# A change to a kernel

A Trainium2 kernel in Tile. Each change is traced through the code before it is run; then its result is given, and at the end why.

## The inputs

From the reference program:

~~~python
kernel_name = 'mk_gnn_resnorm_d4_gnn_r16_f1b5cd'
~~~

The reference program's inputs, by name, type and shape:

~~~text
x: float32 [6250, 160]
src: int32 [100000]
dst: int32 [100000]
edge_attr_16: float32 [100000, 16]
edge_attr_3: float32 [100000, 3]
edge_attr_4: float32 [100000, 4]
edge_attr_64: float32 [100000, 64]
node_vec1: float32 [6250, 1]
L0_gnn_gamma_s: float32 [64]
L0_gnn_beta_s: float32 [64]
L0_gnn_gamma_v: float32 [32]
L0_gnn_Ws_src: float32 [64, 64]
L0_gnn_Wv_src: float32 [32, 32]
L0_gnn_Ws_dst: float32 [64, 64]
L0_gnn_Wv_dst: float32 [32, 32]
L0_gnn_W_rbf: float32 [16, 224]
L0_gnn_W_alpha: float32 [96, 64]
L0_gnn_alpha_dot: float32 [1, 4, 16]
L0_gnn_Ws_val: float32 [96, 64]
L0_gnn_Wv_val: float32 [128, 32]
L0_gnn_Wg: float32 [64, 32]
L0_gnn_w2_ss: float32 [64]
L0_gnn_w2_sv: float32 [64]
L0_gnn_w2_vs: float32 [32]
L0_gnn_w2_vv0: float32 [32]
L0_gnn_w2_vv1: float32 [32]
L0_gnn_Ws_vlin: float32 [96, 64]
L0_gnn_Wv_vlin: float32 [128, 32]
L0_gnn_Wps: float32 [64, 64]
L0_gnn_Wpv: float32 [32, 32]
L1_gnn_W_skip0: float32 [64, 96]
L1_gnn_W_skip1: float32 [32, 32]
L1_gnn_W_nl0: float32 [64, 64]
L1_gnn_W_nl1: float32 [32, 32]
L1_gnn_W_fc1: float32 [64, 64]
L1_gnn_W_fc2: float32 [64, 224]
L1_gnn_W_out_s: float32 [96, 96]
L1_gnn_W_out_v: float32 [128, 32]
L2_gnn_Wfc1: float32 [16, 64]
L2_gnn_Wfc2: float32 [64, 192]
L2_gnn_Wsc0: float32 [64, 64]
L2_gnn_Wsc1: float32 [32, 32]
L2_gnn_Wl1_0: float32 [64, 64]
L2_gnn_Wl1_1: float32 [32, 32]
L2_gnn_Wl2_s: float32 [96, 64]
L2_gnn_Wl2_v: float32 [96, 32]
L2_gnn_Wa: float32 [96, 1]
L3_gnn_lin1_ws: float32 [64, 64]
L3_gnn_lin1_wv: float32 [32, 32]
L3_gnn_fc_w1: float32 [64, 64]
L3_gnn_fc_w2: float32 [64, 224]
L3_gnn_sc_ws: float32 [64, 96]
L3_gnn_sc_wv: float32 [32, 32]
L3_gnn_lin2_ws: float32 [96, 96]
L3_gnn_lin2_wv: float32 [128, 32]
~~~

## The kernel

This version passes the check below. Parts that the changes do not touch are left out, as marked.

~~~python
import math
from contextlib import ExitStack
import concourse.bass as bass
import concourse.tile as tile
from concourse import mybir
from concourse._compat import with_exitstack
from concourse.bass import ds
from concourse.masks import make_identity
F32 = mybir.dt.float32
I32 = mybir.dt.int32
AF = mybir.ActivationFunctionType
ALU = mybir.AluOpType
AX = mybir.AxisListType
PSUM = bass.MemoryType.PSUM
DRAM = bass.MemoryType.DRAM
P = 128
CH = 56
JB = 7
S, V = 64, 32
F = S + 3 * V
EPS = 1e-5
NEG = -1.0e30
GR = 8
WN = 64
WC = 3
WM = 32
HW = 42
FAR = 1.0e6
R2, R3 = 1.0 / math.sqrt(2.0), 1.0 / math.sqrt(3.0)
def bc(ap, axis, n):
    ap = ap.unsqueeze(axis)
    shape = list(ap.shape)
    shape[axis] = n
    return ap.to_broadcast(shape)
@with_exitstack
def kernel_body(ctx: ExitStack, tc: tile.TileContext, t: dict, out: bass.AP):
    nc = tc.nc
    vec, act, pe, pool = nc.vector, nc.scalar, nc.tensor, nc.gpsimd
    NP = t["x"].shape[0]
    J = NP // P
    NB = J // JB
# ... lines 42 to 49 stand in the diff
    NBLK = -(-(NP + WN) // WN)
    NW0 = -(-NCH // WC)
    NBLK0 = NP // WM
    const = ctx.enter_context(tc.tile_pool(name="const", bufs=1))
    dram = ctx.enter_context(tc.tile_pool(name="dram", bufs=1, space=DRAM))
    ident = const.tile([P, P], F32, name="ident")
    make_identity(nc, ident)
    before = const.tile([P, P], F32, name="before")
# ... lines 58 to 63 left out
        base=0,
# ... lines 65 to 71 left out
    ones = const.tile([P, 1], F32, name="ones")
# ... lines 73 to 77 left out
    def load(pool_, src, rows, cols, name):
        w = pool_.tile([rows, cols], F32, name=name)
        nc.sync.dma_start(w, src)
        return w
# ... lines 82 to 86 left out
    def load_diag(pool_, src, name, scale=1.0):
# ... lines 88 to 95 left out
    def load_rows(pool_, src, n, name):
        w = pool_.tile([P, n], F32, name=name)
        nc.sync.dma_start(w, src.rearrange("(o n) -> o n", o=1).to_broadcast([P, n]))
        return w
# ... lines 100 to 112 stand in the diff
    }
    with tc.tile_pool(name="prep", bufs=1) as prep:
        n = NIT * CH
# ... lines 116 to 123 left out
        sh = prep.tile([P, n, 4], F32, name="sh")
# ... lines 125 to 152 left out
        with tc.tile_pool(name="prep_ps", bufs=2, space=PSUM) as ps, tc.tile_pool(name="prep_sb", bufs=3) as sb:
            for c in range(0, NCH, 32):
                m = min(32, NCH - c)
                pt = ps.tile([P, P], F32, name="pt")
                pe.transpose(pt[0 : 4 * m, :], y4[:, c : c + m, :].rearrange("p c i -> p (c i)"), ident)
# ... lines 158 to 167 stand in the diff
    win0G = const.tile([WM, NW0], I32, name="win0G")
    win0F = const.tile([P, NW0], F32, name="win0F")
    win0S = const.tile([P, NW0], I32, name="win0S")
    lane0 = const.tile([P, 1], F32, name="lane0")
    head = const.tile([P, 1], F32, name="head")
    with tc.tile_pool(name="win", bufs=1) as sb, tc.tile_pool(name="winp", bufs=1, space=PSUM) as ps:
# ... lines 174 to 184 left out
        one = sb.tile([1, P], F32, name="one")
        vec.memset(one, 1.0)
        first = sb.tile([1, NW], F32, name="first")
        vec.tensor_copy(first, d[0:1, :].rearrange("p (w c) -> p w c", c=GR // 2)[:, :, 0])
        pb = ps.tile([P, NW], F32, name="pb")
# ... lines 190 to 196 stand in the diff
            vec.tensor_scalar(winF[q, :], pair[q, :, h], lane[q, :], None, ALU.add)
        vec.tensor_copy(winX, winF)
        r = sb.tile([P, NCH], F32, name="r")
        vec.tensor_sub(
            r.rearrange("p (w c) -> p w c", c=GR // 2), d.rearrange("p (w c) -> p w c", c=GR // 2), bc(base, 2, GR // 2)
# ... lines 202 to 213 left out
        pe.matmul(pn, s, ones, start=True, stop=True)
# ... lines 215 to 217 left out
        b0 = sb.tile([1, NW0], F32, name="b0")
# ... lines 219 to 221 left out
        K = tab_n[0]
        vec.memset(hi[0][:, 0:K], -FAR)
        vec.tensor_copy(hi[0][:, K:], b0[:, 0 : NW0 - K])
        step, i = K, 0
# ... lines 226 to 243 left out
        nb = sb.tile([P, NW0], F32, name="nb")
# ... lines 245 to 248 left out
        far = sb.tile([P, NW0], F32, name="far")
        vec.tensor_scalar(far, bd, -FAR, None, ALU.mult)
        vec.tensor_add(win0F, nb, far)
        row = sb.tile([P, NW0], F32, name="row")
# ... lines 253 to 258 left out
        for q in range(WC):
# ... lines 260 to 267 left out
            vec.tensor_tensor(a[:, q:NCH:WC], bq, bd[:, 0:m], ALU.max)
        vec.tensor_scalar(r, d, float(NP - 1), None, ALU.is_lt)
        vec.tensor_mul(a, a, r)
# ... lines 271 to 276 stand in the diff
            pe.transpose(pt[0:m, :], d[:, c : c + m], ident)
            dt = sb.tile([P, P], F32, name="dt")
            vec.tensor_copy(dt[0:m, :], pt[0:m, :])
            nc.sync.dma_start(late0[c : c + m, :], dt[0:m, :])
        vec.tensor_reduce(s, a, AX.X, ALU.max)
        pe.matmul(pn, s, ones, start=True, stop=True)
# ... lines 283 to 300 left out
        pt = ps.tile([P, 4, P], F32, name="pt", bufs=3)
        pe.transpose(pt[0:S, 0, :], x[:, j, 0:S], ident)
        pe.transpose(pt[0 : 3 * V, 1, :], x[:, j, S:F], ident)
        xt = sb.tile([P, 2, P], F32, name="xt")
# ... lines 305 to 324 left out
        ft = sb.tile([P, 2, JB, F], F32, name="ft")
        for j in range(JB):
            xt = transposed(sb, ps, xn, j)
            po = ps.tile([P, 2, F], F32, name="po")
# ... lines 329 to 334 left out
    def pre(sb, ps, l, w, b, by_node):
# ... lines 336 to 338 left out
        ft = sb.tile([P, JB, F], F32, name="ft1")
        sk = sb.tile([P, JB, 192], F32, name="sk")
        for j in range(JB):
            xt = transposed(sb, ps, x, j)
            po = ps.tile([P, 512], F32, name="po")
# ... lines 344 to 351 left out
            else:
                act.copy(ft[:, j, :], po[:, 0:F])
                act.copy(sk[:, j, 0:sw], po[:, F : F + sw])
        s = slice(b * JB, (b + 1) * JB)
        nc.sync.dma_start(node_rows(feat[l + 1][0:NP, :])[:, s, :], ft)
# ... lines 357 to 395 stand in the diff
        tb = tables_of(sb, 0, b).rearrange("p k j (h w) -> p k (j h) w", h=4)
        mx = sb.tile([P, JB * 4], F32, name="mx")
        vec.tensor_reduce(mx, tb[:, :, :, 41].rearrange("p k m -> p m k"), AX.X, ALU.max)
        sc = sb.tile([P, K, JB * 4], F32, name="sc")
# ... lines 400 to 417 left out
            po = ps.tile([P, 512], F32, name="po")
# ... lines 419 to 424 left out
        o, _ = summed(sb, ps, l, w, b)
# ... lines 426 to 456 left out
    def products(sb, f, w, sh, y, tp, G, cross=True):
        fs, fv = f[:, :, 0:S], f[:, :, S:F].rearrange("p g (i c) -> p g i c", i=3)
        vb = tp[:, :, (96 if cross else 97) :].rearrange("p g (i c) -> p g i c", i=3)
        def ws(lo, n):
            return w[:, :, lo : lo + n]
        def wv(lo):
            return bc(w[:, :, lo : lo + V], 2, 3)
        if w is None:
            vec.tensor_mul(tp[:, :, 0:S], fs, y.to_broadcast([P, G, S]))
            vec.tensor_mul(vb[:, :, :, S : S + V], fv, bc(y.to_broadcast([P, G, V]), 2, 3))
            ts = fs
        else:
            u = f
            if y is not None:
                u = sb.tile([P, G, F], F32, name="u_y0", bufs=1)
                vec.tensor_mul(u, f, y.to_broadcast([P, G, F]))
            vec.tensor_mul(tp[:, :, 0:S], u[:, :, 0:S], ws(0, S))
            uv = u[:, :, S:F].rearrange("p g (i c) -> p g i c", i=3)
            vec.tensor_mul(vb[:, :, :, S : S + V], uv, wv(128))
            ts = sb.tile([P, G, S], F32, name="u_ts", bufs=1)
            vec.tensor_mul(ts, fs, ws(S, S))
        vec.tensor_mul(vb[:, :, :, 0:S], bc(ts, 2, 3), bc(sh[:, :, 0:3], 3, S))
        d = sb.tile([P, G, 3, V], F32, name="u_d", bufs=1)
        vec.tensor_mul(d, fv, bc(sh[:, :, 0:3], 3, V))
        vec.tensor_add(d[:, :, 0, :], d[:, :, 0, :], d[:, :, 1, :])
        if w is None:
            vec.tensor_add(tp[:, :, S:96], d[:, :, 0, :], d[:, :, 2, :])
        else:
            vec.tensor_add(d[:, :, 0, :], d[:, :, 0, :], d[:, :, 2, :])
            vec.tensor_mul(tp[:, :, S:96], d[:, :, 0, :], ws(160, V))
        if not cross:
            return
        if w is not None:
            q = sb.tile([P, G, 3, V], F32, name="u_q", bufs=1)
            vec.tensor_mul(q, fv, wv(192))
        else:
            q = fv
        e = sb.tile([P, G, 3, V], F32, name="u_e", bufs=1)
        vec.tensor_mul(d[:, :, 0:2, :], q[:, :, 1:3, :], bc(sh[:, :, 2:4], 3, V))
        vec.tensor_mul(d[:, :, 2, :], q[:, :, 0, :], bc(sh[:, :, 1], 2, V))
        vec.tensor_mul(e[:, :, 0, :], q[:, :, 2, :], bc(sh[:, :, 1], 2, V))
        vec.tensor_mul(e[:, :, 1:3, :], q[:, :, 0:2, :], bc(sh[:, :, 2:4], 3, V))
        vec.tensor_sub(vb[:, :, :, 96:128], d, e)
    def gather(o, table, idx):
        pool.indirect_dma_start(
            out=o,
            out_offset=None,
            in_=table,
            in_offset=bass.IndirectOffsetOnAxis(ap=idx, axis=0),
        )
# ... lines 507 to 509 left out
        same = sb.tile([P, GR, P], F32, name="same")
        vec.tensor_tensor(same, r, bc(idx, 2, P), ALU.is_equal)
        return same
    def scatter_rows(sb, same, idx_f, scat, g, G):
        m = sb.tile([P, G, P], F32, name="earlier", bufs=1)
        vec.tensor_mul(m, same, bc(before, 1, G))
        k = sb.tile([P, G], F32, name="n_earlier", bufs=1)
        vec.tensor_reduce(k, m, AX.X, ALU.add)
        vec.tensor_scalar(k, k, 0.0, None, ALU.is_equal)
        s = slice(g * G, (g + 1) * G)
        r = sb.tile([P, G], F32, name="row", bufs=1)
# ... lines 521 to 614 stand in the diff
        e = sb.tile([P, H * P], F32, name="e", bufs=3)
        for h in range(2):
            nc.sync.dma_start(e[h * S : (h + 1) * S, :], e_at(h))
        same = same_rows(sb, srow, src)
# ... lines 619 to 629 left out
            on = sb.tile([P, H, 2, WN], F32, name="on")
# ... lines 631 to 633 left out
            pt = ps.tile([P, 512], F32, name="ph", bufs=1)
# ... lines 635 to 637 left out
        ph = ps.tile([P, H * P], F32, name="ph", bufs=1)
        pe.matmul(ph, w["w1"], e, start=True, stop=True)
        hid = sb.tile([P, H * P], F32, name="hid")
# ... lines 641 to 654 left out
        for c in range(GR):
            pa = ps.tile([P, 480], F32, name="pa", bufs=2)
# ... lines 657 to 659 left out
            pool.indirect_dma_start(
                out=tabs[1][(g * GR + c) % K][:, :],
                out_offset=bass.IndirectOffsetOnAxis(ap=scat[:, c : c + 1], axis=0),
                in_=o,
# ... lines 664 to 711 stand in the diff
            ai = sb.tile([P, 1], I32, name="ai")
            vec.tensor_copy(ai, at)
            vec.tensor_scalar(at, at, float(WN), None, ALU.add)
# ... lines 715 to 726 stand in the diff
    def crossed(o, x, n, eng):
        b = x.rearrange("p c i (j k) -> p c (i j) k", k=V)
        for k, (p, q) in enumerate(((7, 5), (2, 6), (3, 1))):
            eng.tensor_tensor(o[:, 0:n, k, 96:P], b[:, 0:n, p, :], b[:, 0:n, q, :], ALU.subtract)
    class Window0:
        def __init__(self, w, sb, ps, n, yr, at, gi, y, rows, ids, node_idx, dst, tps):
            self.w, self.sb, self.ps, self.n = w, sb, ps, n
            self.yr, self.at = yr, at
            self.gi, self.y, self.ids, self.node_idx, self.dst = gi, y, ids, node_idx, dst
            self.rows, self.tps = rows, tps
        def load(self):
            sb, n = self.sb, self.n
            self.f = sb.tile([P, WC, F], F32, name="f", bufs=5)
            self.fw = sb.tile([WM, F], F32, name="fw", bufs=5)
            for c in range(n):
                yield gather(self.f[:, c, :], feat[0][:, :], self.gi[:, c : c + 1])
            gather(self.fw, feat[1][:, :], self.node_idx)
            self.dn = sb.tile([P, WC * P], self.dst.dtype, name="dn", bufs=3)
            nc.sync.dma_start(self.dn[:, 0 : n * P], self.dst.to_broadcast([P, n * P]))
        def masks(self):
            sb, e = self.sb, self.n * P
            self.on = sb.tile([P, WC * P], F32, name="on", bufs=3)
# ... lines 749 to 753 left out
            self.row = sb.tile([P, HW], F32, name="row", bufs=10)
# ... lines 755 to 758 left out
        def weights(self):
            n, w = self.n, self.w
            self.wy = self.ps.tile([P, 4, 512], F32, name="wy", bufs=1)
            half, c0 = self.at
            for c in range(n):
                for i in range(4):
                    q = slice(i * 32, (i + 1) * 32)
                    pe.matmul(
                        self.wy[:, i, c * F : (c + 1) * F],
                        self.yr[q, (c0 + c) * P : (c0 + c + 1) * P],
                        w["rbf"][q, half, :],
                        start=True,
                        stop=True,
                    )
# ... lines 773 to 780 left out
            x = self.sb.tile([P, WC, 3, 3 * V], F32, name="x1", bufs=2)
# ... lines 782 to 792 left out
            x = self.sb.tile([P, WC, 3, 3 * V], F32, name="x2", bufs=2)
# ... lines 794 to 808 left out
            self.xt[c] = self.sb.tile([P, 4, P], F32, name="xt", bufs=3)
# ... lines 810 to 832 left out
            self.sc = sb.tile([P, WC, 4], F32, name="sc", bufs=2)
# ... lines 834 to 865 left out
        def sums(self, c):
            if c == 0:
                self.pa = self.ps.tile([P, 481], F32, name="m", bufs=1)
            pe.matmul(self.pa, self.p[:, c * P : (c + 1) * P], self.m2[:, c, 0:481], start=c == 0, stop=c == self.n - 1)
            if c == self.n - 1:
                self.a = self.sb.tile([P, 481], F32, name="a", bufs=4)
                act.copy(self.a, self.pa)
# ... lines 873 to 902 left out
        def write(self, table):
            pool.indirect_dma_start(
                out=table[:, :],
                out_offset=bass.IndirectOffsetOnAxis(ap=self.rows, axis=0),
                in_=self.row,
                in_offset=None,
            )
# ... lines 910 to 925 left out
    def edge_loop0(w, res):
        with tc.tile_pool(name="sb0", bufs=1) as sb, tc.tile_pool(name="ps0", bufs=1, space=PSUM) as ps:
            def rotating(name, k, first):
                ts = [sb.tile([P, WC, 512], F32, name=f"{name}{i}") for i in range(k)]
                for x in ts:
                    vec.memset(x[:, :, 480:512], 0.0)
                    if first:
                        vec.memset(x[:, :, 480:481], first)
# ... lines 934 to 945 stand in the diff
                    return lambda *_: iter(())
            ws, yr = [], None
            with tc.manual_schedule():
                for s in range(NW0 + 10):
                    def at(lag):
# ... lines 951 to 1014 left out
            si = io.tile([P, CH], I32, name="si")
# ... lines 1016 to 1026 left out
            gi = sb.tile([WM, 1], I32, name="gi")
            vec.tensor_copy(gi, at_[0:WM, :])
            ri = sb.tile([P, 1], I32, name="ri")
# ... lines 1030 to 1077 left out
    def resident(wp):
        si = wp.tile([P, NIT, CH], I32, name="r_src")
        nc.sync.dma_start(si, t["src_col"].rearrange("(a p) c -> p a c", p=P))
        sf = wp.tile([P, NCH], F32, name="r_srcf")
        vec.tensor_copy(sf, si.rearrange("p a c -> p (a c)"))
        di = wp.tile([P, NIT, CH], I32, name="r_dst")
# ... lines 1084 to 1098 stand in the diff
        vec.tensor_copy(y5[:, :, 4:5], y5[:, :, 0:1])
        return {
            "src": si.rearrange("p a c -> p (a c)"),
            "srcf": sf,
            "rel": rel,
            "y": y5,
        }
# ... lines 1106 to 1113 stand in the diff
                "beta_s": load_rows(wp, t["L0_gnn_beta_s"], S, "beta_s"),
                "s": [load(wp, t["L0_gnn_Ws_src"], S, S, "ws_src"), load(wp, t["L0_gnn_Ws_dst"], S, S, "ws_dst")],
# ... lines 1116 to 1145 left out
            pt = ps.tile([P, 4, P], F32, name="pt", bufs=3)
# ... lines 1147 to 1149 left out
            po = ps.tile([P, 2, F], F32, name="po")
# ... lines 1151 to 1163 left out
            vec.tensor_scalar(cs[S:96, :], cs[S:96, :], R3, None, ALU.mult)
            vec.tensor_scalar(cv[96:P, :], cv[96:P, :], R2, None, ALU.mult)
            vec.tensor_scalar(ls, ls, cs, 0.5, ALU.mult, ALU.mult)
            vec.tensor_scalar(lv, lv, cv, 0.5, ALU.mult, ALU.mult)
# ... lines 1168 to 1174 stand in the diff
        w1, w2 = {1: ("W_fc1", "W_fc2"), 2: ("Wfc1", "Wfc2"), 3: ("fc_w1", "fc_w2")}[l]
        nin, wn = (16, 192) if l == 2 else (64, 224)
        a = wp.tile([2 * nin, P], F32, name="w1")
        vec.memset(a, 0.0)
        b = wp.tile([P, wn], F32, name="w2")
# ... lines 1180 to 1192 stand in the diff
            os = load_scaled(wp, t[n + "W_out_s"], 96, 96, "os", 1.0 / 32.0)
            ov = load_scaled(wp, t[n + "W_out_v"], P, V, "ov", 1.0 / 32.0)
            return [(0, 96, os, 0, True, True)] + [(96 + i * P, P, ov, 96 + i * V, True, True) for i in range(3)]
# ... lines 1196 to 1199 left out
        rows = 448 if l == 2 else 640
# ... lines 1201 to 1203 left out
        def put(row, src, lo, scale=None):
# ... lines 1205 to 1217 left out
        def vectors(row, a, b, i, sign=1.0):
            put(row, wv[a:b, :], vat + i * V, None if sign == 1.0 else sign)
        scalars(0, 0, S)
# ... lines 1221 to 1237 stand in the diff
    def node_weights(wp, l):
        s8, s32 = 0.125, 1.0 / math.sqrt(32.0)
        fs, fv, ks, kv, a, b = {
# ... lines 1241 to 1250 left out
    for l in (1, 2, 3):
        with tc.tile_pool(name=f"w{l}", bufs=1) as wp:
            with tc.tile_pool(name=f"nodes{l}", bufs=2) as sb, tc.tile_pool(
                name=f"nodes{l}p", bufs=2, space=PSUM
            ) as ps:
# ... lines 1256 to 1267 left out
                for b in range(NB):
                    if l == 1:
                        post0(sb, ps, w0, b)
                    elif l == 2:
                        post_gated(sb, ps, 1, wo, b)
# ... lines 1273 to 1279 stand in the diff
        wo = out_weights(wp, 3)
        for b in range(NB):
            post_gated(sb, ps, 3, wo, b)
            s = slice(b * JB, (b + 1) * JB)
# ... lines 1284 to 1303 left out
    def padded(a, rows, value=0):
# ... lines 1305 to 1335 left out
    res = np.empty((n, F), got.dtype)
    res[:, order] = got[:n]
    return res
~~~

## The check

Each version is built for the chip and then run in the instruction-level simulator with its race detector on. The run must end, and the outputs must be finite and agree with the reference within bounds. A version can fail by a data race, a semaphore race, a deadlock, NaN or inf, wrong values, a read of memory that it has not written, or a refusal by the build. The simulator fills memory that was never written with NaN and refuses most reads of bytes that still belong to an earlier tile. Tile gives a tile its slot at its first write; tiles of one tag take their slots in the order in which the code first writes them, while other ready work may be reordered; a deadlock over slots is found when the kernel is built.

## Change 1, to the kernel above

~~~diff
--- before.py
+++ after.py
@@ -42,8 +42,7 @@
     E = t["src_row"].shape[1]
     NIT = E // (P * CH)
     TRASH = NP
-    ZR = -(-(NP + P) // (NIT * P))
-    NROWS = NIT * ZR * P
+    NROWS = NP + P
     NCH = NIT * CH
     NG = NCH // GR
     NW = 2 * NG
@@ -100,13 +99,14 @@
     late = dram.tile([NIT * P, CH], F32, name="late")
     sh_l1 = dram.tile([NIT * P, CH * 4], F32, name="sh_l1")
     late0 = dram.tile([NCH, P], F32, name="late0")
+    late0e = dram.tile([NIT * P, CH], F32, name="late0e")
     y_rows = dram.tile([NCH * 4, P], F32, name="y_rows")
     feat = [dram.tile([NROWS if i in (1, 2) else NP, F], F32, name=f"feat{i}") for i in range(5)]
     skip_w = {1: 192, 2: 160, 3: 192}
     skip = {l: dram.tile([NP, w], F32, name=f"skip{l}") for l, w in skip_w.items()}
     tab_n = {0: 2, 1: 3, 2: 2, 3: 2}
-    tab_w = {0: HW, 1: 480, 2: 449, 3: 640}
-    tab_r = {0: 4 * (NP + P), 1: NROWS, 2: NROWS, 3: NROWS}
+    tab_w = {0: HW, 1: 480, 2: 161, 3: 160}
+    tab_r = {0: 4 * (NP + P), 1: NROWS, 2: 4 * (NP + P), 3: 4 * (NP + P)}
     tabs = {
         l: [dram.tile([tab_r[l], tab_w[l]], F32, name=f"tab{l}_{k}") for k in range(tab_n[l])]
         for l in range(4)
@@ -158,10 +158,11 @@
                 yt = sb.tile([P, P], F32, name="yt")
                 act.copy(yt[0 : 4 * m, :], pt[0 : 4 * m, :])
                 nc.sync.dma_start(y_rows[4 * c : 4 * (c + m), :], yt[0 : 4 * m, :])
-    winS = const.tile([WN, NW], I32, name="winS")
     winX = const.tile([P, NG], I32, name="winX")
     winF = const.tile([P, NG], F32, name="winF")
     iota_n = const.tile([P, WN], F32, name="iota_n")
+    zeros = const.tile([P, 2560], F32, name="zeros")
+    vec.memset(zeros, 0.0)
     lane = const.tile([P, 1], F32, name="lane")
     todo = const.tile([1, 1], I32, name="todo")
     todo0 = const.tile([1, 1], I32, name="todo0")
@@ -190,7 +191,6 @@
         pe.matmul(pb, one, first, start=True, stop=True)
         base = sb.tile([P, NW], F32, name="base")
         vec.tensor_copy(base, pb)
-        vec.tensor_scalar(winS, base[0:WN, :], lane[0:WN, :], None, ALU.add)
         pair = base.rearrange("p (g h) -> p g h", h=2)
         for h in range(2):
             q = slice(h * WN, (h + 1) * WN)
@@ -271,6 +271,7 @@
         vec.tensor_scalar(d, d, FAR, None, ALU.add)
         vec.tensor_mul(d, d, a)
         vec.tensor_scalar(d, d, -FAR, None, ALU.add)
+        nc.sync.dma_start(late0e.rearrange("(a p) c -> p a c", p=P), d.rearrange("p (a c) -> p a c", a=NIT))
         for c in range(0, NCH, P):
             m = min(P, NCH - c)
             pt = ps.tile([P, P], F32, name="pt")
@@ -357,39 +358,48 @@
         nc.sync.dma_start(node_rows(skip[l])[:, s, :], sk[:, :, 0:sw])
     def tables_of(sb, l, b):
         k = tab_n[l]
-        w = tab_w[l] if l else 4 * HW
-        tb = sb.tile([P, k, JB, w], F32, name="tb", bufs=2 if l == 0 else 1)
+        h = 1 if l == 1 else 4
+        tb = sb.tile([P, k, JB, h * tab_w[l]], F32, name="tb", bufs=2 if l == 0 else 1)
         for i in range(k):
-            view = tabs[l][i][0 : NP if l else 4 * NP, :].rearrange("(p j) w -> p j w" if l else "(p j h) w -> p j (h w)", p=P, j=J)
+            view = tabs[l][i][0 : h * NP, :].rearrange("(p j h) w -> p j (h w)", p=P, j=J)
             eng = nc.sync if i % 2 else nc.scalar
             eng.dma_start(tb[:, i], view[:, b * JB : (b + 1) * JB, :])
         return tb
     def summed(sb, ps, l, w, b):
         tb = tables_of(sb, l, b)
-        for i in range(1, tab_n[l]):
-            vec.tensor_add(tb[:, 0], tb[:, 0], tb[:, i])
+        if l == 2:
+            x = sb.tile([P, JB, 449], F32, name="x2")
+            a, c = (tb[:, i].rearrange("p j (h w) -> p j h w", h=4) for i in range(2))
+            vec.tensor_add(x[:, :, 0:160], a[:, :, 0, 0:160], c[:, :, 0, 0:160])
+            vec.tensor_add(x[:, :, 448], a[:, :, 0, 160], c[:, :, 0, 160])
+            q = x[:, :, 160:448].rearrange("p j (h w) -> p j h w", h=3)
+            vec.tensor_add(q, a[:, :, 1:4, 0:96], c[:, :, 1:4, 0:96])
+        else:
+            for i in range(1, tab_n[l]):
+                vec.tensor_add(tb[:, 0], tb[:, 0], tb[:, i])
+            x = tb[:, 0]
         o = sb.tile([P, JB, 192], F32, name="sums")
         for j in range(JB):
             po = ps.tile([P, 512], F32, name="po")
-            xs, n = [], 0
+            xs_, n = [], 0
             for k in range(0, len(w), 4):
                 part = w[k : k + 4]
                 pt = ps.tile([P, 4, P], F32, name="pt", bufs=3)
                 for q, (lo, m, *_) in enumerate(part):
-                    pe.transpose(pt[0:m, q, :], tb[:, 0, j, lo : lo + m], ident)
+                    pe.transpose(pt[0:m, q, :], x[:, j, lo : lo + m], ident)
                 xt = sb.tile([P, 4, P], F32, name=f"st{k}")
                 if all(m == P for _, m, *_ in part):
                     act.copy(xt[:, 0 : len(part), :], pt[:, 0 : len(part), :])
                 else:
                     for q, (lo, m, *_) in enumerate(part):
                         act.copy(xt[0:m, q, :], pt[0:m, q, :])
-                xs += [xt[0:m, q, :] for q, (lo, m, *_) in enumerate(part)]
-            for x, (lo, m, m_w, at, first, last) in zip(xs, w):
+                xs_ += [xt[0:m, q, :] for q, (lo, m, *_) in enumerate(part)]
+            for xt, (lo, m, m_w, at, first, last) in zip(xs_, w):
                 c = m_w.shape[-1]
-                pe.matmul(po[:, at : at + c], x, m_w, start=first, stop=last)
+                pe.matmul(po[:, at : at + c], xt, m_w, start=first, stop=last)
                 n = max(n, at + c)
             vec.tensor_copy(o[:, j, 0:n], po[:, 0:n])
-        return o, tb[:, 0, :, tab_w[l] - 1]
+        return o, x[:, :, 448] if l == 2 else None
     def post0(sb, ps, w, b):
         x = X[:, b * JB : (b + 1) * JB, :]
         K = tab_n[0]
@@ -521,94 +531,202 @@
         vec.tensor_scalar(r, idx_f[:, s], trash, None, ALU.subtract)
         vec.tensor_mul(r, r, k)
         vec.tensor_scalar(scat[:, s], r, trash, None, ALU.add)
-    def blocks(l):
-        if l == 3:
-            return 13 * V, [
-                [(8, 1, 5, 0)],
-                [(1, 1, 3, 160), (6, 1, 2, 256)],
-                [(0, 1, 3, 320), (5, 2, 2, 416)],
-                [(1, 1, 2, 480), (4, 1, 3, 544)],
-            ]
-        return 10 * V, [[(5, 1, 5, 0)], [(1, 1, 3, 160)], [(0, 1, 3, 256)], [(1, 1, 2, 352), (4, 1, 1, 416)]]
-    def group23(l, w, sb, ps, g, gi, rel, y, e_at, sc):
-        K = tab_n[l]
-        wn = 192 if l == 2 else 224
-        nin = w["nin"]
-        H = GR // 2
-        f = sb.tile([P, GR, F], F32, name="f", bufs=3)
-        for c in range(GR):
-            gather(f[:, c, :], feat[l + 1][:, :], gi[:, c : c + 1])
-        e = sb.tile([2 * nin, H * P], F32, name="e", bufs=3)
-        for h in range(2):
-            nc.sync.dma_start(e[h * nin : (h + 1) * nin, :], e_at(h))
-        on = sb.tile([P, GR, WN], F32, name="on")
-        vec.tensor_tensor(on, bc(rel, 2, WN), bc(iota_n, 1, GR), ALU.is_equal)
-        oy = sb.tile([P, GR, 4, WN], F32, name="oy")
-        vec.tensor_mul(oy, bc(on, 2, 4), bc(y, 3, WN))
-        ph = ps.tile([P, H * P], F32, name="ph", bufs=1)
-        pe.matmul(ph, w["w1"], e, start=True, stop=True)
-        hid = sb.tile([P, H * P], F32, name="hid")
-        act.activation(hid, ph, AF.Silu, scale=w["hs"])
-        ww = sb.tile([P, GR, wn], F32, name="ww")
-        for c in range(0, H, 2):
-            pw = [ps.tile([P, 2, wn], F32, name="pw", bufs=3) for h in range(2)]
-            for k in range(2):
-                for h in range(2):
-                    q = slice(h * S, (h + 1) * S)
-                    pe.matmul(pw[h][:, k, :], hid[q, (c + k) * P : (c + k + 1) * P], w["w2"][q, :], start=True, stop=True)
-            for h in range(2):
-                act.copy(ww[:, h * H + c : h * H + c + 2, :], pw[h])
-        n, parts = blocks(l)
-        pr = sb.tile([P, GR, n], F32, name="pr")
-        fs, fv = f[:, :, 0:S], f[:, :, S:F].rearrange("p g (i c) -> p g i c", i=3)
-        pb = pr.rearrange("p g (b c) -> p g b c", c=V)
-        lo = 8 if l == 3 else 5
-        vec.tensor_mul(pr[:, :, lo * V : lo * V + S], fs, ww[:, :, 0:S])
-        vec.tensor_mul(pr[:, :, V : V + S], fs, ww[:, :, S : 2 * S])
-        vec.tensor_mul(pb[:, :, lo + 2 : lo + 5, :], fv, bc(ww[:, :, 128:160], 2, 3))
-        vec.tensor_mul(pb[:, :, 3:5, :], fv[:, :, 0:3:2, :], bc(ww[:, :, 160:192], 2, 2))
-        vec.tensor_mul(pb[:, :, 0, :], fv[:, :, 1, :], ww[:, :, 160:192])
-        if l == 3:
-            vec.tensor_mul(pb[:, :, 5:8, :], fv, bc(ww[:, :, 192:224], 2, 3))
-        nb = 1 if l == 2 else 2
-        pa = ps.tile([P, nb, 512], F32, name="pa", bufs=2)
-        for c in range(H):
-            for i in range(4):
-                for q, (b0, step, m, at) in enumerate(parts[i]):
-                    bank, col = (at // 320, at % 320) if l == 3 else (0, at)
-                    first = c == 0 and q == 0 and (i == 0 or (l == 3 and i == 2))
-                    for h in range(2):
-                        pe.matmul(
-                            pa[h * WN : (h + 1) * WN, bank, col : col + m * V],
-                            oy[:, h * H + c, i, :],
-                            pb[:, h * H + c, b0 : b0 + (m - 1) * step + 1 : step, :],
-                            start=first,
-                            stop=c == H - 1,
-                            skip_group_check=True,
-                        )
+    class Pair23:
+        BLOCKS = {
+            2: (10, [[(5, 1, 5)], [(0, 1, 3)], [(1, 1, 3)], [(1, 1, 2), (4, 1, 1)]]),
+            3: (13, [[(8, 1, 5)], [(2, 1, 5)], [(0, 1, 5)], [(1, 1, 3), (5, 2, 2)]]),
+        }
+        def __init__(self, l, w, sb, ps, ns, gi, rel, y, e_at, rows, prs, os):
+            self.l, self.w, self.sb, self.ps, self.ns = l, w, sb, ps, ns
+            self.gi, self.rel, self.y, self.e_at, self.rows, self.prs, self.os = gi, rel, y, e_at, rows, prs, os
+            self.n = sum(ns)
+            self.halves = [h for h in range(2) if ns[h]]
+        def load(self):
+            sb, nin = self.sb, self.w["nin"]
+            self.f = sb.tile([P, 2 * WC, F], F32, name="f", bufs=4)
+            self.e = sb.tile([2 * nin, WC * P], F32, name="e", bufs=4)
+            for h in self.halves:
+                nc.sync.dma_start(self.e[h * nin : (h + 1) * nin, 0 : self.ns[h] * P], self.e_at(h))
+            for c in range(self.n):
+                yield gather(self.f[:, c, :], feat[self.l + 1][:, :], self.gi[:, c : c + 1])
+        def hidden(self):
+            w, m = self.w, self.ns[0] * P
+            ph = self.ps.tile([P, 512], F32, name="pp", bufs=2)
+            lo = self.ns[1] * P
+            for q, k in ((slice(0, lo), 2 * w["nin"]), (slice(lo, m), w["nin"])):
+                if q.start < q.stop:
+                    pe.matmul(ph[:, q], w["w1"][0:k, :], self.e[0:k, q], start=True, stop=True)
+            self.hid = self.sb.tile([P, WC * P], F32, name="hid", bufs=2)
+            act.activation(self.hid[:, 0:m], ph[:, 0:m], AF.Silu, scale=w["hs"])
+        def weights(self):
+            w, w_z = self.w["w2"], self.w["w2z"]
+            wn = w.shape[-1]
+            self.ww = self.ps.tile([P, 2 * WC, 256], F32, name="ww", bufs=2)
+            for q in (0, WC + 1, 1, WC + 2, 2, WC):
+                h, c = q // WC, q % WC
+                if c < self.ns[h]:
+                    k = slice(0, P) if q in (2, WC) else slice(h * S, (h + 1) * S)
+                    m = w_z[:, h, :] if q in (2, WC) else w[k, :]
+                    pe.matmul(self.ww[:, q, 0:wn], self.hid[k, c * P : (c + 1) * P], m, start=True, stop=True)
+            if self.l == 2:
+                self.wy = self.sb.tile([P, 2 * WC, 96], F32, name="wy", bufs=2)
+                for c in range(self.n):
+                    act.activation(self.wy[:, c, :], self.ww[:, c, 0:96], AF.Copy, scale=self.y[:, c, 0:1])
+        def places(self):
+            n = self.n
+            self.oy = oy = self.sb.tile([P, 2 * WC, P], F32, name="oy", bufs=3)
+            oy4 = oy.rearrange("p c (i m) -> p c i m", i=4)[:, 0:n]
+            eq = (bc(self.rel, 2, WM), bc(iota_n[:, 0:WM], 1, n), ALU.is_equal)
+            if self.l == 2:
+                vec.tensor_tensor(oy4[:, :, 0, :], *eq)
+                vec.tensor_mul(oy4[:, :, 1:4, :], bc(oy4[:, :, 0, :], 2, 3), bc(self.y[:, :, 1:4], 3, WM))
+            else:
+                on = self.sb.tile([P, 2 * WC, WM], F32, name="on", bufs=2)
+                vec.tensor_tensor(on[:, 0:n], *eq)
+                vec.tensor_mul(oy4, bc(on[:, 0:n], 2, 4), bc(self.y, 3, WM))
+        def products(self):
+            l, n = self.l, self.n
+            self.pr = next(self.prs)
+            pr = self.pr[:, 0:n]
+            f, ww = self.f[:, 0:n], self.ww[:, 0:n]
+            fs, fv = f[:, :, 0:S], f[:, :, S:F].rearrange("p g (i c) -> p g i c", i=3)
+            lo = 8 if l == 3 else 5
+            pb = pr[:, :, 0 : (lo + 5) * V].rearrange("p g (b c) -> p g b c", c=V)
+            wy = ww if l == 3 else self.wy[:, 0:n]
+            def pairs(b0, b1, y, w):
+                vec.tensor_mul(pb[:, :, b0 : b1 + 1 : b1 - b0, :], fv[:, :, 0:3:2, :], bc(w, 2, 2))
+                vec.tensor_mul(pb[:, :, y, :], fv[:, :, 1, :], w)
+            vec.tensor_mul(pr[:, :, lo * V : (lo + 2) * V], fs, wy[:, :, 0:S])
+            vec.tensor_mul(pb[:, :, lo + 2 : lo + 5, :], fv, bc(wy[:, :, S:96], 2, 3))
+            if l == 3:
+                vec.tensor_mul(pr[:, :, 2 * V : 4 * V], fs, ww[:, :, 96:160])
+                pairs(6, 7, 0, ww[:, :, 160:192])
+                pairs(1, 4, 5, ww[:, :, 192:224])
+            else:
+                vec.tensor_mul(pr[:, :, V : 3 * V], fs, ww[:, :, 96:160])
+                pairs(0, 4, 3, ww[:, :, 160:192])
+        def sums(self, h):
+            nb, parts = self.BLOCKS[self.l]
+            m = nb * V + (self.l == 2)
+            pa = self.ps.tile([P, 512], F32, name="pp", bufs=2)
+            for c in range(self.ns[h]):
+                q = h * WC + c
+                pe.matmul(pa[:, 0:m], self.oy[:, q, :], self.pr[:, q, 0:m], start=c == 0, stop=c == self.ns[h] - 1)
+            if h == 0:
+                self.o = [None] * 2
+            o = self.o[h] = next(self.os)
+            for i, ps_ in enumerate(parts):
+                q, at = slice(i * WM, (i + 1) * WM), 0
+                for b0, step, k in ps_:
+                    e = k * V + (self.l == 2 and i == 0)
+                    if step == 1:
+                        act.copy(o[q, at : at + e], pa[q, b0 * V : b0 * V + e])
+                    else:
+                        x = pa[q, 0 : nb * V].rearrange("p (b c) -> p b c", c=V)
+                        act.copy(o[q, at : at + e].rearrange("p (b c) -> p b c", c=V), x[:, b0 : b0 + (k - 1) * step + 1 : step, :])
+                    at += k * V
+        def write(self, h, op=ALU.bypass):
+            pool.indirect_dma_start(
+                out=tabs[self.l][h][:, :],
+                out_offset=bass.IndirectOffsetOnAxis(ap=self.rows[h], axis=0),
+                in_=self.o[h],
+                in_offset=None,
+                compute_op=op,
+            )
+    def edge_loop23(l, w, res):
+        ft = {2: "es16T", 3: "ef64T"}[l]
+        def rotating(sb, k):
+            nb = Pair23.BLOCKS[l][0]
+            ts = [sb.tile([P, 2 * WC, nb * V + (l == 2)], F32, name=f"pr{i}") for i in range(k)]
             if l == 2:
-                for h in range(2):
-                    pe.matmul(
-                        pa[h * WN : (h + 1) * WN, 0, 448:449],
-                        on[:, h * H + c, :],
-                        ones,
-                        start=False,
-                        stop=c == H - 1,
-                        skip_group_check=True,
-                    )
-        o = sb.tile([P, tab_w[l]], F32, name="o")
-        if l == 3:
-            act.copy(o.rearrange("p (a b) -> p a b", a=2), pa[:, :, 0:320])
-        else:
-            act.copy(o, pa[:, 0, 0:449])
-        for h in range(2):
-            pool.indirect_dma_start(
-                out=tabs[l][h % K][:, :],
-                out_offset=bass.IndirectOffsetOnAxis(ap=sc[h], axis=0),
-                in_=o[h * WN : (h + 1) * WN, :],
-                in_offset=None,
-                compute_op=ALU.add,
-            )
+                for x in ts:
+                    vec.memset(x[:, :, nb * V : nb * V + 1], 1.0)
+            while True:
+                yield from ts
+        def rows_of(sb, k):
+            ts = [sb.tile([P, tab_w[l]], F32, name=f"o{i}") for i in range(k)]
+            if l == 2:
+                for x in ts:
+                    vec.memset(x, 0.0)
+            while True:
+                yield from ts
+        with tc.tile_pool(name=f"sb{l}", bufs=1) as sb, tc.tile_pool(name=f"ps{l}", bufs=1, space=PSUM) as ps:
+            prs = rotating(sb, 3)
+            os = rows_of(sb, 8)
+            xs = []
+            NPAIR = -(-NW0 // 2)
+            with tc.manual_schedule():
+                for s in range(NPAIR + 4):
+                    if s < NPAIR:
+                        c0 = s * 2 * WC
+                        ns = [max(0, min(WC, NCH - c0 - h * WC)) for h in range(2)]
+                        q = slice(c0, c0 + sum(ns))
+                        def e_at(h, c0=c0, ns=ns):
+                            c = c0 + h * WC
+                            return t[ft][:, c * P : (c + ns[h]) * P]
+                        rows = [win0S[:, 2 * s + h : 2 * s + h + 1] for h in range(2) if ns[h]]
+                        xs.append(Pair23(l, w, sb, ps, ns, res["src"][:, q], res["rel"][:, q], res["y"][:, q, 0:4], e_at, rows, prs, os))
+                    x0, x1, x2, x3, x4 = (xs[s - k] if 0 <= s - k < NPAIR else None for k in range(5))
+                    load = x0.load() if x0 else iter(())
+                    if x4:
+                        x4.write(0)
+                    for _ in range(3):
+                        next(load, None)
+                    if x2:
+                        x2.places()
+                    if x3:
+                        x3.sums(0)
+                    if x1:
+                        x1.hidden()
+                    if x2:
+                        x2.weights()
+                        x2.products()
+                    if x4 and 1 in x4.halves:
+                        x4.write(1)
+                    for _ in load:
+                        pass
+                    if x3 and 1 in x3.halves:
+                        x3.sums(1)
+        with ExitStack() as c2:
+            n = nc.values_load(todo0[0:1, 0:1], min_val=0, max_val=NIT)
+            it = c2.enter_context(tc.For_i(0, n, 1))
+            io = c2.enter_context(tc.tile_pool(name=f"late{l}", bufs=1))
+            rows = ds(it * P, P)
+            far = io.tile([P, CH], F32, name="far")
+            nc.sync.dma_start(far, late0e[rows, :])
+            si = io.tile([P, CH], I32, name="si")
+            nc.sync.dma_start(si, t["src_col"][rows, :])
+            y = io.tile([P, CH, 4], F32, name="y")
+            nc.sync.dma_start(y, t["ea5"][rows, :].rearrange("p (c i) -> p c i", i=5)[:, :, 0:4])
+            at = io.tile([P, 1], F32, name="at")
+            vec.tensor_copy(at, lane0)
+            c2.enter_context(tc.For_i(0, NBLK0, 1))
+            sb = c2.enter_context(tc.tile_pool(name=f"lsb{l}", bufs=1))
+            ps = c2.enter_context(tc.tile_pool(name=f"lps{l}", bufs=1, space=PSUM))
+            prs = rotating(sb, 1)
+            os = rows_of(sb, 4)
+            rel = sb.tile([P, CH], F32, name="rel")
+            vec.tensor_scalar(rel, far, at[:, 0:1], None, ALU.subtract)
+            vec.tensor_scalar(rel, rel, lane0, None, ALU.add)
+            ri = sb.tile([P, 1], I32, name="ri")
+            vec.tensor_scalar(ri, at, 4.0, head, ALU.mult, ALU.add)
+            vec.tensor_scalar(at, at, float(WM), None, ALU.add)
+            for c0 in range(0, CH, 2 * WC):
+                ns = [max(0, min(WC, CH - c0 - h * WC)) for h in range(2)]
+                q = slice(c0, c0 + sum(ns))
+                def e_at(h, c0=c0, ns=ns):
+                    return t[ft][:, ds(it * (CH * P) + (c0 + h * WC) * P, ns[h] * P)]
+                x = Pair23(l, w, sb, ps, ns, si[:, q], rel[:, q], y[:, q, :], e_at, [ri, ri], prs, os)
+                for _ in x.load():
+                    pass
+                x.hidden()
+                x.weights()
+                x.places()
+                x.products()
+                for h in x.halves:
+                    x.sums(h)
+                for h in x.halves:
+                    x.write(h, ALU.add)
     def group1(w, sb, ps, g, dst, rel, sh, e_at, src, srow, sc):
         H = GR // 2
         K = tab_n[1]
@@ -664,48 +782,38 @@
                 in_offset=None,
                 compute_op=ALU.add,
             )
-    def edge_loop(l, w, res):
-        ft = {1: "ef64T", 2: "es16T", 3: "ef64T"}[l]
-        nin = w["nin"]
+    def edge_loop1(w, res):
         H = GR // 2
-        with tc.tile_pool(name=f"sb{l}", bufs=2) as sb, tc.tile_pool(name=f"ps{l}", bufs=2, space=PSUM) as ps:
-            if l == 1:
-                sh = sb.tile([P, NIT, CH * 4], F32, name="r_sh", bufs=1)
-                nc.sync.dma_start(sh, sh_l1.rearrange("(a p) m -> p a m", p=P))
-                sh = sh.rearrange("p a (c i) -> p (a c) i", i=4)
+        with tc.tile_pool(name="sb1", bufs=2) as sb, tc.tile_pool(name="ps1", bufs=2, space=PSUM) as ps:
+            sh = sb.tile([P, NIT, CH * 4], F32, name="r_sh", bufs=1)
+            nc.sync.dma_start(sh, sh_l1.rearrange("(a p) m -> p a m", p=P))
+            sh = sh.rearrange("p a (c i) -> p (a c) i", i=4)
             for g in range(NG):
                 s = slice(g * GR, (g + 1) * GR)
                 def e_at(h, g=g):
-                    return t[ft][:, (g * GR + h * H) * P : (g * GR + (h + 1) * H) * P]
-                if l == 1:
-                    def dst_at(h, g=g):
-                        return t["dst_row"][0:1, (g * GR + h * H) * P : (g * GR + (h + 1) * H) * P]
-                    srow = t["src_row"][0:1, g * GR * P : (g + 1) * GR * P]
-                    group1(w, sb, ps, g, dst_at, None, sh[:, s, :], e_at, res["srcf"][:, s], srow, (winX[:, g : g + 1], winF[:, g : g + 1]))
-                else:
-                    sc = [winS[:, 2 * g + h : 2 * g + h + 1] for h in range(2)]
-                    group23(l, w, sb, ps, g, res["src"][:, s], res["rel"][:, s], res["y"][:, s, 0:4], e_at, sc)
+                    return t["ef64T"][:, (g * GR + h * H) * P : (g * GR + (h + 1) * H) * P]
+                def dst_at(h, g=g):
+                    return t["dst_row"][0:1, (g * GR + h * H) * P : (g * GR + (h + 1) * H) * P]
+                srow = t["src_row"][0:1, g * GR * P : (g + 1) * GR * P]
+                group1(w, sb, ps, g, dst_at, None, sh[:, s, :], e_at, res["srcf"][:, s], srow, (winX[:, g : g + 1], winF[:, g : g + 1]))
         with ExitStack() as c2:
             n = nc.values_load(todo[0:1, 0:1], min_val=0, max_val=NIT)
             it = c2.enter_context(tc.For_i(0, n, 1))
-            io = c2.enter_context(tc.tile_pool(name=f"late{l}", bufs=1))
+            io = c2.enter_context(tc.tile_pool(name="late1", bufs=1))
             rows = ds(it * P, P)
             far = io.tile([P, CH], F32, name="far")
             nc.sync.dma_start(far, late[rows, :])
             si = io.tile([P, CH], I32, name="si")
             nc.sync.dma_start(si, t["src_col"][rows, :])
             y = io.tile([P, CH, 4], F32, name="y")
-            if l == 1:
-                sf = io.tile([P, CH], F32, name="sf")
-                vec.tensor_copy(sf, si)
-                nc.sync.dma_start(y, sh_l1[rows, :].rearrange("p (c i) -> p c i", i=4))
-            else:
-                nc.sync.dma_start(y, t["ea5"][rows, :].rearrange("p (c i) -> p c i", i=5)[:, :, 0:4])
+            sf = io.tile([P, CH], F32, name="sf")
+            vec.tensor_copy(sf, si)
+            nc.sync.dma_start(y, sh_l1[rows, :].rearrange("p (c i) -> p c i", i=4))
             at = io.tile([P, 1], F32, name="at")
             vec.tensor_copy(at, lane)
             c2.enter_context(tc.For_i(0, NBLK, 1))
-            sb = c2.enter_context(tc.tile_pool(name=f"lsb{l}", bufs=1))
-            ps = c2.enter_context(tc.tile_pool(name=f"lps{l}", bufs=2, space=PSUM))
+            sb = c2.enter_context(tc.tile_pool(name="lsb1", bufs=1))
+            ps = c2.enter_context(tc.tile_pool(name="lps1", bufs=2, space=PSUM))
             rel = sb.tile([P, CH], F32, name="rel")
             vec.tensor_scalar(rel, far, at[:, 0:1], None, ALU.subtract)
             vec.tensor_scalar(rel, rel, lane, None, ALU.add)
@@ -715,12 +823,9 @@
             for g in range(CH // GR):
                 s = slice(g * GR, (g + 1) * GR)
                 def e_at(h, g=g):
-                    return t[ft][:, ds(it * (CH * P) + (g * GR + h * H) * P, H * P)]
-                if l == 1:
-                    srow = t["src_row"][0:1, ds(it * (CH * P) + g * GR * P, GR * P)]
-                    group1(w, sb, ps, g, None, rel[:, s], y[:, s, :], e_at, sf[:, s], srow, (ai,))
-                else:
-                    group23(l, w, sb, ps, g, si[:, s], rel[:, s], y[:, s, :], e_at, [ai[0:WN, :]] * 2)
+                    return t["ef64T"][:, ds(it * (CH * P) + (g * GR + h * H) * P, H * P)]
+                srow = t["src_row"][0:1, ds(it * (CH * P) + g * GR * P, GR * P)]
+                group1(w, sb, ps, g, None, rel[:, s], y[:, s, :], e_at, sf[:, s], srow, (ai,))
     def dotted(o, x, n):
         b = x.rearrange("p c i (j k) -> p c (i j) k", k=V)
         vec.tensor_reduce(o[:, 0:n, 3, S:96], b[:, 0:n, 0:9:4, :].rearrange("p c b k -> p c k b"), AX.X, ALU.add)
@@ -934,12 +1039,16 @@
                 while True:
                     yield from ts
             tps = (rotating("tp", 2, 0.0), rotating("m2", 3, 1.0))
-            fills = [(l, k, r) for r in range(0, NROWS // P, ZR) for l in range(1, 4) for k in range(tab_n[l])]
+            ZC = zeros.shape[-1]
+            fills = [
+                (l, k, c) for l in range(1, 4) for k in range(tab_n[l]) for c in range(0, tab_r[l] // P * tab_w[l], ZC)
+            ]
             def fill():
                 if fills:
-                    l, k, r = fills.pop(0)
-                    view = tabs[l][k].rearrange("(p r) w -> p r w", p=P)
-                    nc.sync.dma_start(view[:, r : r + ZR, :], w["zeros"][:, :, 0 : tab_w[l]])
+                    l, k, c = fills.pop(0)
+                    view = tabs[l][k].rearrange("(p r) w -> p (r w)", p=P)
+                    m = min(ZC, view.shape[1] - c)
+                    nc.sync.dma_start(view[:, c : c + m], zeros[:, 0:m])
             class none:
                 n = 0
                 def __getattr__(self, name):
@@ -1084,15 +1193,16 @@
         nc.sync.dma_start(di, t["dst_col"].rearrange("(a p) c -> p a c", p=P))
         rel = wp.tile([P, NCH], F32, name="r_rel")
         vec.tensor_copy(rel, di.rearrange("p a c -> p (a c)"))
-        r = rel.rearrange("p (g h c) -> p g h c", h=2, c=GR // 2)
-        fi = wp.tile([1, NW], F32, name="r_first")
-        vec.tensor_copy(fi, rel[0:1, :].rearrange("p (w c) -> p w c", c=GR // 2)[:, :, 0])
+        fi = wp.tile([1, NW0], F32, name="r_first")
+        vec.tensor_copy(fi, rel[0:1, 0:NCH:WC])
         one = wp.tile([1, P], F32, name="r_one")
         vec.memset(one, 1.0)
         with tc.tile_pool(name="r_ps", bufs=1, space=PSUM) as ps:
-            pb = ps.tile([P, NW], F32, name="r_pb")
+            pb = ps.tile([P, NW0], F32, name="r_pb")
             pe.matmul(pb, one, fi, start=True, stop=True)
-            vec.tensor_sub(r, r, bc(pb.rearrange("p (g h) -> p g h", h=2), 3, GR // 2))
+            for q in range(WC):
+                r = rel[:, q:NCH:WC]
+                vec.tensor_sub(r, r, pb[:, 0 : r.shape[-1]])
         y = wp.tile([P, NIT, CH * 5], F32, name="r_y")
         nc.sync.dma_start(y, t["ea5"].rearrange("(a p) m -> p a m", p=P))
         y5 = y.rearrange("p a (c i) -> p (a c) i", i=5)
@@ -1106,8 +1216,6 @@
     res = resident(ctx.enter_context(tc.tile_pool(name="resident", bufs=1)))
     with ExitStack() as c0:
         wp = c0.enter_context(tc.tile_pool(name="w0", bufs=1))
-        zeros = wp.tile([P, ZR, 640], F32, name="zeros")
-        vec.memset(zeros, 0.0)
         with tc.tile_pool(name="nodes0", bufs=2) as sb, tc.tile_pool(name="nodes0p", bufs=2, space=PSUM) as ps:
             w = {
                 "gamma_s": load_rows(wp, t["L0_gnn_gamma_s"], S, "gamma_s"),
@@ -1168,7 +1276,6 @@
             adot = wp.tile([P, S], F32, name="adot")
             nc.sync.dma_start(adot, t["L0_gnn_alpha_dot"].rearrange("o h a -> o (h a)").to_broadcast([P, S]))
             we = {"rbf": rbf, "ms": ms, "mv": load(wp, t["L0_gnn_Wv_val"], P, V, "w_mv"), "ls": ls, "lv": lv, "adot": adot}
-        we["zeros"] = zeros
         edge_loop0(we, res)
     def edge_weights(wp, l):
         n = f"L{l}_gnn_"
@@ -1180,13 +1287,24 @@
         for h in range(2):
             q = slice(h * S, (h + 1) * S)
             nc.sync.dma_start(a[h * nin : (h + 1) * nin, q], t[n + w1])
-            nc.sync.dma_start(b[q, :], t[n + w2])
+            if l == 1:
+                nc.sync.dma_start(b[q, :], t[n + w2])
+            else:
+                for to, lo, m in ((0, 0, S), (S, 128, V), (96, S, S), (160, 160, wn - 160)):
+                    nc.sync.dma_start(b[q, to : to + m], t[n + w2][:, lo : lo + m])
         if l != 1:
             vec.tensor_scalar(b, b, 0.125, None, ALU.mult)
         vec.tensor_scalar(b[:, 160:192], b[:, 160:192], R3, None, ALU.mult)
         if l != 2:
             vec.tensor_scalar(b[:, 192:224], b[:, 192:224], R2, None, ALU.mult)
-        return {"w1": a, "w2": b, "nin": nin, "hs": {1: 1.0, 2: 0.25, 3: 0.125}[l]}
+        bz = None
+        if l != 1:
+            bz = wp.tile([P, 2, wn], F32, name="w2z")
+            vec.memset(bz, 0.0)
+            for h in range(2):
+                q = slice(h * S, (h + 1) * S)
+                vec.tensor_copy(bz[q, h, :], b[q, :])
+        return {"w1": a, "w2": b, "w2z": bz, "nin": nin, "hs": {1: 1.0, 2: 0.25, 3: 0.125}[l]}
     def out_weights(wp, l):
         n = f"L{l}_gnn_"
         if l == 1:
@@ -1221,17 +1339,18 @@
         for i in range(3):
             vectors(S + i * V, S, 96, i)
         if l == 2:
-            for i, (s_, d_) in enumerate(((160, 224), (288, 256), (352, 416))):
+            for i, (s_, d_) in enumerate(((192, 160), (256, 320), (352, 416))):
                 vectors(s_, 0, S, i)
                 scalars(d_, S, 96)
             vec.tensor_scalar(big, big, r, None, ALU.mult)
         else:
-            for i, (s_, d_, c_) in enumerate(((160, 224, 256), (352, 320, 416), (480, 544, 576))):
+            for i, (s_, d_, c_) in enumerate(
+                ((160, 288, {1: 256, 2: 224}), (384, 320, {0: 352, 2: 448}), (512, 608, {0: 480, 1: 576}))
+            ):
                 vectors(s_, 0, S, i)
                 scalars(d_, S, 96)
-                for j in sorted({0, 1, 2} - {i}):
-                    vectors(c_, 96, P, 3 - i - j, -1.0 if (j - i) % 3 == 1 else 1.0)
-                    c_ += V
+                for j, at in c_.items():
+                    vectors(at, 96, P, 3 - i - j, -1.0 if (j - i) % 3 == 1 else 1.0)
             vec.tensor_scalar(big[:, :, 0:96], big[:, :, 0:96], 0.25 / math.sqrt(96.0), None, ALU.mult)
             vec.tensor_scalar(big[:, :, 96:192], big[:, :, 96:192], 0.25 / math.sqrt(128.0), None, ALU.mult)
         return [(k * P, min(P, rows - k * P), big[0 : min(P, rows - k * P), k, :], 0, k == 0, k == nk - 1) for k in range(nk)]
@@ -1273,7 +1392,7 @@
                     else:
                         post2(sb, ps, wo, b)
                     pre(sb, ps, l, w, b, l != 1)
-            edge_loop(l, we, res)
+            edge_loop1(we, res) if l == 1 else edge_loop23(l, we, res)
     with tc.tile_pool(name="w4", bufs=1) as wp, tc.tile_pool(name="nodes4", bufs=2) as sb, tc.tile_pool(
         name="nodes4p", bufs=2, space=PSUM
     ) as ps:
~~~

### Trace

1. The hunks, in order.
- `NROWS` becomes `NP + P`; `ZR` goes.
- New DRAM tile `late0e`; `tab_w` for layers 2 and 3 becomes 161 and 160, with `4 * (NP + P)` rows.
- `winS` goes; `zeros` [P, 2560] moves to `const`.
- `d` is stored to `late0e`.
- `tables_of` and `summed` read four rows per node, except in layer 1; new tile `x2` of 449 columns.
- `group23` is replaced by `Pair23` and `edge_loop23`: PSUM tags `pp` and `ww`; SBUF tags `f`, `e`, `hid`, `wy`, `oy`, `on`, `pr{i}`, `o{i}`.
- `edge_loop` becomes `edge_loop1`.
- `fill` zeroes the tables in flat column pieces.
- `rel` is taken against windows of `WC` chunks.
- `w2` columns are permuted; new `w2z`.
- Row offsets in `out_weights` change; the dispatch changes.

2. PSUM space. `pp` is [P, 512] fp32, one bank, two buffers. `ww` is 6 × 256 × 4 = 6144 bytes, three banks, two buffers. The total is 2 + 6 = 8 banks, 16384 bytes, exactly the limit. The late pool `lps` opens after `ps` closes and asks the same 8.

3. Do slots deadlock? Per trip the `pp` order is `pa` (`x3.sums(0)`), `ph` (`x1.hidden()`), `pa` (`x3.sums(1)`). Each is read at once by ScalarE copies or the Silu, so the third tile waits only on reads issued earlier. `f` is loaded at lag 0 and read at lag 2, three live of four. `e` lives lags 0 to 1, `hid` lags 1 to 2 with two buffers; `x1.hidden()` is issued before `x2.weights()`, so two are live. `oy` is written at lag 2 and read at lag 3, two live of three. No cycle forms.

4. Rotating tiles. `pr` has three tiles, written at lag 2 and read at lag 3. `o` has eight tiles, two taken per trip at lag 3 and stored at lag 4, so four are live. In the late loop one `pr` serves, and `sums` runs before the next `products`.

5. Do row tiles of TensorE share a bank of `ww`? The Trainium skill, page "PSUM — Partial Sum Buffer", states that two TensorE writes from different row tiles of one tiling mode into one bank and quadrant collide. Slot `q` is 1 KiB, so bank 0 holds q = 0, 1, bank 1 holds q = 2, 3 and bank 2 holds q = 4, 5. Slots 0 and 1 use rows 0:64. Slots 4 and 5 use rows 64:128. Slots 2 and 3 take `k = slice(0, P)` with `w_z`, the full array. No bank has two different row tiles. The largest write ends at column 256 + 224 = 480 of 512.

6. `hidden`. With `ns = [3, 3]`, `lo = m = 384` and one matmul runs. For a tail such as `ns = [2, 0]` (late loop: 56 = 9 × 6 + 2), `lo = 0` and only `e[0:nin]` is read, which `load` wrote. `w1[0:nin, :]` is zero in columns 64:128, so `hid` rows 64:128 are Silu(0) = 0 and written. With two matmuls the columns are disjoint and both have `start=True`; the second clears bits, not data. The first contracts over `2 * nin` rows, the second over `nin`, both from partition 0, so they are not separate row positions.

7. Index continuity. Chunks of half 1 sit at `q = h * WC + c`, while `f`, `pr` and `ww` use `0:n`. Half 1 exists only when `ns[0] = 3`, so the two agree. `products` reads `ww` columns below `wn` only: up to 224 for layer 3, up to 192 for layer 2. Each `tensor_mul` has one PSUM input.

8. Is all of `pr` written? Layer 3 writes blocks 8-9, 10-12, 2-3, then 6, 7, 0 and 1, 4, 5: all 13. Layer 2 writes 5-6, 7-9, 1-2, then 0, 4, 3, and column 320 holds the memset 1.0. `m` is 416 or 321, within a bank.

9. Is all of `o` written? Layer 3 copies 5, 5, 5 and 3 + 2 blocks, 160 columns in each quadrant. Layer 2 copies 161, 96, 96, 96 columns; `vec.memset(x, 0.0)` in `rows_of` covers the rest, since the generator body runs at the first `next`.

10. Layer 2 values. With X = blocks 1-2, `pairs(0, 4, 3)` gives 0 = v0, 4 = v2, 3 = v1. Quadrant 1 holds [v0, X], at rows 160 and 192. Quadrant 2 holds [X, v1], at 256 and 320. Quadrant 3 holds [X, v2], at 352 and 416. These match `((192, 160), (256, 320), (352, 416))`. The factor `y0` moves from `oy` into `wy`, so quadrant 0 keeps a plain count in column 160, which `summed` moves to 448.

11. Layer 3 values. Dot blocks are 6 = d0, 0 = d1, 7 = d2; cross blocks are 1 = c0, 5 = c1, 4 = c2. Quadrant 1, blocks 2-6, is [X, c2, c1, d0]: 160, 224, 256, 288. Quadrant 2, blocks 0-4, is [d1, c0, X, c2]: 320, 352, 384, 448. Quadrant 3 is [c0, X] then 5, 7: 480, 512, 576, 608. All three tuples agree. The permuted `w2` is [0:64, 128:160, 64:128, 160:], as `products` reads it, and the `R3` and `R2` columns stay in place.

12. Do the scatters lose or race data? `write` uses `ALU.bypass`, so even windows overwrite rows in table 0 and odd windows in table 1. Two windows of one parity must not hold live data for the same node. `Window0.write` uses `win0S` with two tables, and `K = tab_n[0]` enters the computation of `hi` from the window bases `b0`. The lines that form `win0S`, and that choose the table in layer 0, are left out. One difference shows: `rel` subtracts the first destination of the window for every window, while `win0F = nb + far` pushes windows marked `bd` away. Such a window still forms sums in `Pair23`; whether `win0S` sends them to trash rows is in the left-out lines. The table has `4 * P` spare rows for that. Tile tracks the table tiles, which orders fills, scatters and reads.

13. Fills. A view has `tab_r // P * tab_w` columns, an integer since `NP = J * P`, and `min(ZC, ...)` clips the tail. The list length is now about (3 × 480 + 2 × 644 + 2 × 640)(J + 1)/2560, near 1.6 (J + 1). The calls to `fill` are left out, so whether the list drains is not shown; an unfilled row would give NaN in `summed`.

14. Other new reads. `late0e` is written from the finished `d` before the late loop. `w2z` is memset, then copied after scaling. `zeros` adds 10 KiB for the whole kernel; the SBUF total cannot be formed. `winS` has no printed reader left.

15. Weighing. No printed line yields a certain fault. The riskiest new access is the pair of half-array matmuls into `ww`, closed by `k = slice(0, P) if q in (2, WC)`. The open points, the draining of `fills`, the rows in `win0S` and SBUF space, rest on left-out lines. The forecast is a pass.

Verdict before the run: it passes the check (chance of passing: 70 in 100).

### Result

The version passed the check. It also gave the right result on a Trainium2 chip.

## Why change 1 passed

A near version failed with a data race:

~~~text
PsumBankConflict: PSUM bank conflict (core 0): PE WRITE(ww_63790) and the earlier PE WRITE(ww_63790) both use PSUM bank 3, partitions 0-31, and nothing orders them: the earlier instruction is PE instruction #18604 and engine PE is only synchronized with PE instructions through #18601. PSUM collision: two Tensor Engine matmuls from different row tiles (stationary operands at SBUF partitions 64 and 0, tiling mode 64x128) write the same PSUM bank quadrant (partitions 0-127 and 0-127) without ordering. The PE array runs different row tiles of one tiling mode concurrently; on trn2 this is NRT error 1004 (PSUM_COLLISION) at 4 or more fp32 columns per matmul and silently wrong sums at 1-2 columns.
[cut]
~~~

From that version to this one (the hunks that bear on the fault; 6 others are left out):

~~~diff
--- before.py
+++ after.py
@@ -553,18 +553,20 @@
             w, m = self.w, self.ns[0] * P
             ph = self.ps.tile([P, 512], F32, name="pp", bufs=2)
-            k = len(self.halves) * w["nin"]
-            pe.matmul(ph[:, 0:m], w["w1"][0:k, :], self.e[0:k, 0:m], start=True, stop=True)
+            lo = self.ns[1] * P
+            for q, k in ((slice(0, lo), 2 * w["nin"]), (slice(lo, m), w["nin"])):
+                if q.start < q.stop:
+                    pe.matmul(ph[:, q], w["w1"][0:k, :], self.e[0:k, q], start=True, stop=True)
             self.hid = self.sb.tile([P, WC * P], F32, name="hid", bufs=2)
             act.activation(self.hid[:, 0:m], ph[:, 0:m], AF.Silu, scale=w["hs"])
         def weights(self):
-            w = self.w["w2"]
+            w, w_z = self.w["w2"], self.w["w2z"]
             wn = w.shape[-1]
             self.ww = self.ps.tile([P, 2 * WC, 256], F32, name="ww", bufs=2)
-            for c in range(self.ns[0]):
-                for h in self.halves:
-                    if c < self.ns[h]:
-                        q = slice(h * S, (h + 1) * S)
-                        o = self.ww[:, h * WC + c, 0:wn]
-                        pe.matmul(o, self.hid[q, c * P : (c + 1) * P], w[q, :], start=True, stop=True)
+            for q in (0, WC + 1, 1, WC + 2, 2, WC):
+                h, c = q // WC, q % WC
+                if c < self.ns[h]:
+                    k = slice(0, P) if q in (2, WC) else slice(h * S, (h + 1) * S)
+                    m = w_z[:, h, :] if q in (2, WC) else w[k, :]
+                    pe.matmul(self.ww[:, q, 0:wn], self.hid[k, c * P : (c + 1) * P], m, start=True, stop=True)
             if self.l == 2:
                 self.wy = self.sb.tile([P, 2 * WC, 96], F32, name="wy", bufs=2)
@@ -1295,5 +1298,12 @@
         if l != 2:
             vec.tensor_scalar(b[:, 192:224], b[:, 192:224], R2, None, ALU.mult)
-        return {"w1": a, "w2": b, "nin": nin, "hs": {1: 1.0, 2: 0.25, 3: 0.125}[l]}
+        bz = None
+        if l != 1:
+            bz = wp.tile([P, 2, wn], F32, name="w2z")
+            vec.memset(bz, 0.0)
+            for h in range(2):
+                q = slice(h * S, (h + 1) * S)
+                vec.tensor_copy(bz[q, h, :], b[q, :])
+        return {"w1": a, "w2": b, "w2z": bz, "nin": nin, "hs": {1: 1.0, 2: 0.25, 3: 0.125}[l]}
     def out_weights(wp, l):
         n = f"L{l}_gnn_"
~~~

The tightest place is `ww` in `Pair23.weights`. A slot is 256 × 4 = 1024 bytes, so two slots share a 2 KiB bank: (0, 1), (2, 3), (4, 5). With `WC = 3` the halves split between slots 2 and 3, inside the middle bank. The rule comes from the Trainium skill, page "PSUM — Partial Sum Buffer": unordered TensorE writes from different row tiles of one tiling mode into one bank and quadrant collide. The message states the same rule.

The near version used `q = slice(h * S, (h + 1) * S)` for every slot, so slot 2 took `hid` partitions 0:64 and slot 3 took 64:128. This fits the message: operands at "partitions 64 and 0, tiling mode 64x128", both writing `ww`. The message names no slots; #18604 and the later write are likely slots 3 and 2, the only pair of different halves in one bank.

The passing line is `k = slice(0, P) if q in (2, WC)`. Both slots of the middle bank run on the full array with `w_z[:, h, :]`, whose other half is zeroed by `vec.memset(bz, 0.0)`, so the sums are unchanged. The removed `group23` was protected by a separate `pw` tile per half. The chip run of this version was right; no chip run of the near version is shown.

The trace in hindsight. Step 5 decided it: its bank map of `ww`, the same in both versions, shows the shared middle bank, and the full-array matmuls for slots 2 and 3 are exactly what the near version lacked. One sentence of step 7 is false in its letter: in layer 2 the two `tensor_mul` calls that read `self.wy` have no PSUM input, so the true count is at most one, which is what the rule needs. Steps 12, 13 and 14 rested on left-out lines: the rows in `win0S`, the calls to `fill`, and the SBUF total. The pass settles SBUF space, and for the tested inputs the scatter rows and the zero fills. Step 6, two contraction depths into one `pp` bank, was closed by argument from the start partition; the pass covers it only if a tail with both halves unequal occurs, which the printed shapes do not show.

To carry over. When a change packs outputs of half-array matmuls (operands at partitions 0 and 64) into one multi-bank PSUM tile, map each slot to its 2 KiB bank and check that no bank receives unordered writes from both row tiles. An odd number of 1 KiB slots per half puts the boundary inside a bank.
